# Prologue of the graph-attention kernel: a third staging buffer for the first mask tiles, and the waits on their stores to DRAM

A Trainium2 kernel in raw Bass, reviewed for correctness before it was run.

## The reference

~~~python
import numpy as np
import jax
import jax.numpy as jnp
def _softmax(x, axis=-1):
    return jax.nn.softmax(x, axis=axis)
def _gelu(x):
    return jax.nn.gelu(x, approximate=True)
def _silu(x):
    return jax.nn.silu(x)
def _sigmoid(x):
    return jax.nn.sigmoid(x)
def _layernorm(x, axis=-1, eps=1e-05):
    m = jnp.mean(x, axis=axis, keepdims=True)
    v = jnp.var(x, axis=axis, keepdims=True)
    return (x - m) / jnp.sqrt(v + eps)
def _scatter_add(tgt, idx, src, axis=0):
    return tgt.at[idx].add(src)
def _segment_sum(src, seg, n):
    return jax.ops.segment_sum(src, seg, n)
kernel_name = 'mk_adj_resnorm_d1_adj_r2_cd0312'
def setup_inputs(seed: int=0):
    np.random.seed(seed)
    _w = jnp.asarray
    def _rec_inputs():
        import jax
        import jax.numpy as jnp
        _gk = jax.random.key(seed)
        x = -0.000929 + 1 * jax.random.normal(jax.random.fold_in(_gk, 1), (2048, 256), jnp.float32)
        _a = jax.random.bernoulli(jax.random.fold_in(_gk, 2), 0.00390625, (2048, 2048))
        _af = _a.astype(jnp.float32)
        _af = _af * jax.random.uniform(jax.random.fold_in(_gk, 3), (2048, 2048), jnp.float32, 0.05, 5.22011)
        adj = _af
        return (x, adj)
    x, adj = _rec_inputs()
    def _L0_gnn_setup():
        import jax, jax.numpy as jnp
        import numpy as np
        N = 1024
        HID = 256
        H = 8
        key = jax.random.key(seed)
        ks = jax.random.split(key, 8)
        x = jax.random.normal(ks[0], (N, HID), dtype=jnp.float32)
        sp = jax.random.normal(ks[1], (N, N), dtype=jnp.float32)
        zero_mask = jax.random.uniform(ks[2], (N, N)) < 0.2
        spatial_encoding = jnp.where(zero_mask, 0.0, sp)
        edge_encoding = jax.random.normal(ks[3], (N, N), dtype=jnp.float32)
        s = 1.0 / np.sqrt(HID)
        Wq = jax.random.normal(ks[4], (HID, HID * H), dtype=jnp.float32) * s
        Wk = jax.random.normal(ks[5], (HID, HID * H), dtype=jnp.float32) * s
        Wv = jax.random.normal(ks[6], (HID, HID * H), dtype=jnp.float32) * s
        Wout = jax.random.normal(ks[7], (HID * H, HID), dtype=jnp.float32) * (1.0 / np.sqrt(HID * H))
        return {'x': x, 'spatial_encoding': spatial_encoding, 'edge_encoding': edge_encoding, 'Wq': Wq, 'Wk': Wk, 'Wv': Wv, 'Wout': Wout}
    _L0_gnn_all = _L0_gnn_setup()
    _L0_gnn_in = {k: v for k, v in _L0_gnn_all.items() if k in ('Wq', 'Wk', 'Wv', 'Wout')}
    del _L0_gnn_all
    return {'x': x, 'adj': adj, 'L0_gnn_Wq': _L0_gnn_in['Wq'], 'L0_gnn_Wk': _L0_gnn_in['Wk'], 'L0_gnn_Wv': _L0_gnn_in['Wv'], 'L0_gnn_Wout': _L0_gnn_in['Wout']}
def reference(x, adj, L0_gnn_Wq, L0_gnn_Wk, L0_gnn_Wv, L0_gnn_Wout):
    import jax
    import jax.numpy as jnp
    def _L0_gnn_ref(x, spatial_encoding, edge_encoding, Wq, Wk, Wv, Wout):
        import jax, jax.numpy as jnp
        import numpy as np
        N = 1024
        HID = 256
        H = 8
        n, d = x.shape
        h = Wq.shape[1] // d
        scale = d ** (-0.5)
        q = (x @ Wq).reshape(h, n, d)
        k = (x @ Wk).reshape(h, n, d)
        v = (x @ Wv).reshape(h, n, d)
        a = jnp.einsum('hnd,hmd->hnm', q, k) * scale
        a = a + spatial_encoding + edge_encoding
        mask = spatial_encoding == 0.0
        a = jnp.where(mask, -1000000.0, a)
        a = jax.nn.softmax(a, axis=-1)
        a = jnp.where(mask, 0.0, a)
        out = jnp.einsum('hnm,hmd->hnd', a, v)
        out = out.transpose(1, 0, 2).reshape(n, h * d)
        return out @ Wout
    x = _layernorm(x + _L0_gnn_ref(x, adj, adj, L0_gnn_Wq, L0_gnn_Wk, L0_gnn_Wv, L0_gnn_Wout), axis=-1)
    return x
_drawn_inputs = setup_inputs
def setup_inputs(seed=0):
    import zlib
    import numpy as np
    out = dict(_drawn_inputs(seed))
    spreads = {}
    factors = {}
    for name, (base, spread) in spreads.items():
        noise = np.random.default_rng([zlib.crc32(name.encode()), seed]).standard_normal(out[name].shape)
        drawn = base * np.exp(spread * noise) if base else spread * noise
        out[name] = jnp.asarray(drawn.astype(out[name].dtype))
    for name, factor in factors.items():
        out[name] = (out[name] * factor).astype(out[name].dtype)
    return out
~~~

## The kernel before

This version passed the check below.

~~~python
from contextlib import ExitStack
import concourse.bass as bass
from concourse import mybir
F32 = mybir.dt.float32
F32R = mybir.dt.float32r
ALU = mybir.AluOpType
ACT = mybir.ActivationFunctionType
AX_X = mybir.AxisListType.X
P = 128
BANK = 512
HI, LO = 0, 1
BIG = 2.0 ** 100
FLOOR = -1.0e6
NO_FLOOR = -(2.0 ** 120)
LOWEST = -3.0e38
EPS = 1e-5
def columns(w, c, size):
    return w.rearrange("(k p) n -> p k n", p=P)[:, :, bass.ds(c * size, size)]
def graph_attention_layernorm(nc, x, adj, wq, wk, wv, wout, out):
    N, D = x.shape
    H = wq.shape[1] // D
    C = N // (N // H)
    R = N // H
    KC = D // P
    HALVES = R // P
    TILES = C * HALVES
    BANKS = N // BANK
    TPB = BANK // P
    SCALE = float(D) ** -0.5
    assert C == H and KC == 2 and HALVES == 2 and BANKS == 4 and BANK == KC * R
    with ExitStack() as ctx:
        def sem(name):
            return ctx.enter_context(nc.semaphore(name))
        def sbuf(name, shape, dt=F32, where=ctx):
            return where.enter_context(nc.sbuf_tensor(name, shape, dt))
        m_dram = nc.dram_tensor("m_dram", [TILES, P, N], F32, kind="Internal").ap()
        y_acc = sbuf("y_acc", [P, TILES, D])
        ident = sbuf("ident", [P, P])
        k0 = sbuf("k0", [P, 2, KC, N], F32R)
        v0 = sbuf("v0", [P, TILES, 2, D], F32R)
        q_split = sbuf("q_split", [P, 2, KC, R], F32R)
        vt_split = sbuf("vt_split", [P, 2, KC, R], F32R)
        w_split = {n: sbuf(n, [P, 2, KC, D], F32R) for n in ("w_q", "w_k", "w_v")}
        before = ExitStack()
        raw_x, raw_wout = [], None
        for what in ("x0", "x1", "wout"):
            sbuf("high_of_" + what, [P, KC, D], where=before)
            raw_wout = sbuf("raw_" + what, [P, KC, D], where=before)
            raw_x.append(raw_wout)
        raw_x.pop()
        before.close()
        xt = [sbuf(f"xt{par}", [P, 2, KC, D], F32R) for par in range(2)]
        w_out = sbuf("w_out", [P, 2, KC, D], F32R)
        raw = {n: sbuf("raw_" + n, [P, KC, D]) for n in ("w_q", "w_k", "w_v")}
        m_sb = sbuf("m_sb", [P, BANKS, BANK])
        t_p = sbuf("t_p", [P, N])
        zero_mark = sbuf("zero_mark", [P, BANK], mybir.dt.uint8)
        small = sbuf("small", [P, 160])
        taken = [0]
        def part_of_small(n):
            taken[0] += n
            return small[:, taken[0] - n:taken[0]]
        bank_max = part_of_small(BANKS + 1)
        neg_max, row_sum, floor_exp, denom, rdenom = (part_of_small(1) for _ in range(5))
        chunk_count = part_of_small(BANKS)
        count = part_of_small(TILES)
        no_mask = part_of_small(TILES + 1)
        bn = part_of_small(6)
        mean_var = part_of_small(2 * TILES).rearrange("p (t s) -> p t s", s=2)
        var_eps, std, rstd, newton = (part_of_small(TILES) for _ in range(4))
        bank = [ctx.enter_context(nc.psum_tensor(f"bank{b}", [P, BANK], F32)) for b in range(8)]
        score_bank, pt_bank, y_bank, proj_bank = bank[0:4], bank[4:6], bank[6], bank[7]
        x_loaded, xt_turned, xt_hi, xt_lo = sem("x_loaded"), sem("xt_turned"), sem("xt_hi"), sem("xt_lo")
        wout_loaded, wout_hi, wout_lo = sem("wout_loaded"), sem("wout_hi"), sem("wout_lo")
        y_init = sem("y_init")
        m_loaded = [sem(f"m_loaded{b}") for b in range(BANKS)]
        q_done, k_done, vt_done, v_done = sem("q_done"), sem("k_done"), sem("vt_done"), sem("v_done")
        q_hi, k_hi, vt_hi, v_hi = sem("q_hi"), sem("k_hi"), sem("vt_hi"), sem("v_hi")
        q_lo, k_lo, vt_lo, v_lo = sem("q_lo"), sem("k_lo"), sem("vt_lo"), sem("v_lo")
        scores_done, scored = sem("scores_done"), sem("scored")
        w_hi = {n: sem("hi_" + n) for n in raw}
        w_lo = {n: sem("lo_" + n) for n in raw}
        raw_loaded = {n: sem("loaded_raw_" + n) for n in raw}
        adj_loaded = [sem(f"adj_loaded{i}") for i in range(BANKS)]
        marked, m_chunk, counted, m_stored = sem("marked"), sem("m_chunk"), sem("counted"), sem("m_stored")
        floor_copied, max_ready, exp_done, floor_done = (sem("floor_copied"), sem("max_ready"), sem("exp_done"),
                                                         sem("floor_done"))
        denom_ready, rdenom_ready = sem("denom_ready"), sem("rdenom_ready")
        floors_ready = sem("floors_ready")
        turned, pt_hi, pt_lo = sem("turned"), sem("pt_hi"), sem("pt_lo")
        y_done, y_half, y_added = sem("y_done"), sem("y_half"), sem("y_added")
        adj_rows = adj.rearrange("(f p c) j -> c f p j", f=HALVES, c=C)
        x_tokens = x.rearrange("(f p c) e -> f p c e", f=HALVES, c=C)
        out_tokens = out.rearrange("(f p c) e -> f p c e", f=HALVES, c=C)
        y_tokens = y_acc[:].rearrange("p (c f) e -> p f c e", f=HALVES)
        TERMS = [(a, b, k) for k in range(KC) for a, b in ((HI, HI), (HI, LO), (LO, HI))]
        def project(dst, left, right):
            for o in range(2):
                for i, (a, b, k) in enumerate(TERMS):
                    mm = nc.tensor.matmul(dst[:, o * R:(o + 1) * R], left[:, a, k, o * P:(o + 1) * P],
                                          right[:, b, k, :], start=(i == 0), stop=(i == len(TERMS) - 1))
            return mm
        def scores(k_both, f, b):
            for i, (a, kk, k) in enumerate(TERMS):
                mm = nc.tensor.matmul(score_bank[b][:], q_split[:, a, k, f * P:(f + 1) * P],
                                      k_both[:, kk, k, b * BANK:(b + 1) * BANK],
                                      start=(i == 0), stop=(i == len(TERMS) - 1))
            mm.then_inc(scores_done, 1)
        def turn_x(pe, par, bank_of_x, loads):
            pe.wait_ge(x_loaded, loads)
            for kc in range(KC):
                for f in range(HALVES):
                    mm = nc.tensor.transpose(bank_of_x[:, kc * R + f * P:kc * R + (f + 1) * P],
                                             raw_x[par][:, f, kc * P:(kc + 1) * P], ident[:])
            mm.then_inc(xt_turned, 1)
        def hi_of(act, done, value, dst, src, hi_sem, scale=1.0):
            act.wait_ge(done, value)
            nc.scalar.activation(dst, src, ACT.Copy, scale=scale).then_inc(hi_sem, 1)
        def exp_tile(act, value):
            act.wait_ge(max_ready, value)
            nc.scalar.activation(t_p[:], t_p[:], ACT.Exp, bias=neg_max, scale=1.0,
                                 accum_out=row_sum).then_inc(exp_done, 1)
            nc.scalar.activation(floor_exp, bank_max[:, BANKS:BANKS + 1], ACT.Exp, bias=neg_max,
                                 scale=1.0).then_inc(floor_done, 1)
        def hi_w(act, name, src, loads_sem, loads, used, uses):
            act.wait_ge(loads_sem, loads)
            if uses is not None:
                act.wait_ge(used, uses)
            nc.scalar.activation(w_split[name][:, HI], src, ACT.Copy).then_inc(w_hi[name], 1)
        def hi_wout(act, pieces):
            act.wait_ge(wout_loaded, pieces * 16)
            nc.scalar.activation(w_out[:, HI], raw_wout[:], ACT.Copy).then_inc(wout_hi, 1)
        def lo_w(pool, name, src, value):
            pool.wait_ge(w_hi[name], value)
            nc.gpsimd.tensor_tensor(w_split[name][:, LO], src, w_split[name][:, HI].bitcast(F32),
                                    ALU.subtract).then_inc(w_lo[name], 1)
        def lo_wout(pool, value):
            pool.wait_ge(wout_hi, value)
            nc.gpsimd.tensor_tensor(w_out[:, LO], raw_wout[:], w_out[:, HI].bitcast(F32),
                                    ALU.subtract).then_inc(wout_lo, 1)
        def lo_of(dve, hi_sem, value, dst, hi, src, lo_sem, scale=None):
            dve.wait_ge(hi_sem, value)
            if scale is None:
                ins = nc.vector.tensor_tensor(dst, src, hi.bitcast(F32), ALU.subtract)
            else:
                ins = nc.vector.scalar_tensor_tensor(out=dst, in0=src, scalar=scale, in1=hi.bitcast(F32),
                                                     op0=ALU.mult, op1=ALU.subtract)
            ins.then_inc(lo_sem, 1)
        def score(b, tile):
            if b == 0:
                nc.vector.tensor_scalar(bank_max[:, BANKS:BANKS + 1], no_mask[:, bass.ds(tile, 1)], FLOOR, None,
                                        ALU.add).then_inc(floor_copied, 1)
            nc.vector.tensor_tensor_reduce(out=t_p[:, b * BANK:(b + 1) * BANK], in0=score_bank[b][:],
                                           in1=m_sb[:, b, :], scale=2.0, scalar=LOWEST, op0=ALU.add,
                                           op1=ALU.max, accum_out=bank_max[:, b:b + 1]).then_inc(scored, 1)
        def row_max(dve, value, floors):
            dve.wait_ge(floor_copied, floors)
            dve.wait_ge(scored, value)
            nc.vector.tensor_reduce(neg_max, bank_max, AX_X, ALU.max, negate=True).then_inc(max_ready, 1)
        def build_chunk(dve, v, q):
            rows = BANK // C
            goal = m_sb[:].rearrange("p b k -> p (b k)") if isinstance(v, int) and v == 0 else m_build[:]
            s4 = v * BANKS if isinstance(v, int) else dve.snap(v * BANKS)
            dve.wait_ge(adj_loaded[q], v * 16 + 16)
            if not (isinstance(v, int) and v == 0 and q == 0):
                dve.wait_ge(m_chunk, s4 + q if q else s4)
            nc.vector.tensor_scalar(zero_mark[:], adj_chunk[q][:], 0.0, None, ALU.is_equal, ALU.add,
                                    accum_out=chunk_count[:, q:q + 1]).then_inc(marked, 1)
            dve.wait_ge(marked, s4 + (q + 1))
            if q == 0 and not (isinstance(v, int) and v <= 1):
                dve.wait_ge(m_stored, v * 16)
            nc.vector.scalar_tensor_tensor(
                out=goal.rearrange("p (c r) -> p c r", c=C)[:, :, q * rows:(q + 1) * rows],
                in0=zero_mark[:].rearrange("p (r c) -> p c r", c=C), scalar=-BIG,
                in1=adj_chunk[q][:].rearrange("p (r c) -> p c r", c=C),
                op0=ALU.mult, op1=ALU.add).then_inc(m_chunk, 1)
            if q == BANKS - 1:
                nc.vector.tensor_reduce(count[:, bass.ds(v, 1)], chunk_count, AX_X, ALU.add).then_inc(counted, 1)
                dve.wait_ge(counted, v + 1)
                nc.vector.tensor_scalar(no_mask[:, bass.ds(v, 1)], count[:, bass.ds(v, 1)], 0.0, NO_FLOOR,
                                        ALU.is_equal, ALU.mult).then_inc(floors_ready, 1)
        def k_part(k_both, part, c):
            return k_both[:, part, :, bass.ds(c * R, R)]
        def v_part(v_both, part, c):
            return v_both[:, bass.ds(c * HALVES, HALVES), part, :]
        def halves(bank_ap):
            return bank_ap[:].rearrange("p (o r) -> p o r", o=2)
        def rows_of(w, h):
            return w[bass.ds(h * R, R), :].rearrange("(a p) e -> p a e", p=P)
        def load_x(sp, par, h):
            sp.dma_start(raw_x[par][:], rows_of(x, h)).then_inc(x_loaded, 16)
        def load_wout(sp, h):
            sp.dma_start(raw_wout[:], rows_of(wout, h)).then_inc(wout_loaded, 16)
        def load_raw(sp, name, c):
            w = {"w_q": wq, "w_k": wk, "w_v": wv}[name]
            sp.dma_start(raw[name][:], columns(w, c, D)).then_inc(raw_loaded[name], 16)
        def load_adj(sp, q, c, f):
            sp.dma_start(adj_chunk[q][:], adj_rows[c, f][:, q * BANK:(q + 1) * BANK]).then_inc(adj_loaded[q], 16)
        def store_m(sp, tile):
            made = m_sb[:].rearrange("p b k -> p (b k)") if isinstance(tile, int) and tile == 0 else m_build[:]
            sp.dma_start(m_dram[tile], made).then_inc(m_stored, 16)
        def load_m(sp, b, tile):
            sp.dma_start(m_sb[:, b, :], m_dram[tile][:, b * BANK:(b + 1) * BANK]).then_inc(m_loaded[b], 16)
        early = ExitStack()
        places, adj_chunk = [], []
        def place():
            places.append(sbuf(f"place{len(places)}", [P, KC, D], where=early))
        for row in range(2 * KC):
            for _ in range(N // BANK - 1):
                place()
            adj_chunk.append(sbuf(f"adj_chunk{row}", [P, BANK], where=early))
        for _ in range(TILES - BANKS):
            place()
        m_build = sbuf("m_build", [P, N], where=early)
        early.close()
        k1 = sbuf("k1", [P, 2, KC, N], F32R)
        v1 = sbuf("v1", [P, TILES, 2, D], F32R)
        PT_SLOTS = 2
        pt = [sbuf(f"pt_{'hl'[part]}", [P, PT_SLOTS, BANK], F32R) for part in (HI, LO)]
        EARLY_TILES = 4
        early_w = {("w_v", c): places[2 * c] for c in range(C)}
        early_w.update({("w_k", c): places[2 * c + 1] for c in range(C)})
        early_w["w_q", 0] = places[2 * C]
        early_loaded = {key: sem("loaded_early_%s%d" % key) for key in early_w}
        ident_ready, ident_filled, no_mask_copied = sem("ident_ready"), sem("ident_filled"), sem("no_mask_copied")
        w_src = {"w_k": wk, "w_q": wq, "w_v": wv}
        k_bank, vt_banks, x_banks, v_bank = score_bank[0], pt_bank, score_bank[1:3], proj_bank
        with nc.Block() as block:
            @block.sync
            def _(sp):
                def load_early(name, c):
                    sp.dma_start(early_w[name, c][:], columns(w_src[name], c, D)).then_inc(early_loaded[name, c], 16)
                load_x(sp, 0, 0)
                load_early("w_v", 0)
                load_early("w_k", 0)
                load_wout(sp, 0)
                load_early("w_v", 1)
                for q in range(BANKS // 2):
                    load_adj(sp, q, 0, 0)
                load_early("w_k", 1)
                sp.wait_ge(x_loaded, 16)
                load_x(sp, 1, 1)
                for q in range(BANKS // 2, BANKS):
                    load_adj(sp, q, 0, 0)
                for c in range(2, C):
                    load_early("w_v", c)
                    load_early("w_k", c)
                load_early("w_q", 0)
                load_raw(sp, "w_q", 1)
                load_raw(sp, "w_k", 0)
                load_raw(sp, "w_v", 0)
                for t in range(EARLY_TILES):
                    for q in range(BANKS):
                        sp.wait_ge(m_chunk, t * BANKS + q + 1)
                        load_adj(sp, q, (t + 1) // 2, (t + 1) % 2)
                    store_m(sp, t)
                sp.wait_ge(v_done, C)
                load_wout(sp, 1)
                sp.wait_ge(m_stored, 16 * 2)
                for b in range(BANKS):
                    sp.wait_ge(scored, b + 1)
                    load_m(sp, b, 1)
                for f in range(HALVES):
                    sp.dma_start(y_tokens[:, f], x_tokens[f]).then_inc(y_init, 16)
            @block.gpsimd
            def _(pool):
                nc.gpsimd.memset(t_p[:, 0:P], 1.0).then_inc(ident_filled, 1)
                pool.wait_ge(ident_filled, 1)
                nc.gpsimd.affine_select(out=ident[:], in_=t_p[:, 0:P], compare_op=ALU.is_equal, fill=0.0, base=0,
                                        pattern=[[-1, P]], channel_multiplier=1).then_inc(ident_ready, 1)
                lo_w(pool, "w_v", early_w["w_v", 0][:], 1)
                lo_w(pool, "w_k", early_w["w_k", 0][:], 1)
                lo_w(pool, "w_v", early_w["w_v", 1][:], 2)
                lo_wout(pool, 1)
                for c in range(1, C):
                    lo_w(pool, "w_k", early_w["w_k", c][:], c + 1)
                    if c + 1 < C:
                        lo_w(pool, "w_v", early_w["w_v", c + 1][:], c + 2)
                lo_w(pool, "w_q", early_w["w_q", 0][:], 1)
            @block.scalar
            def _(act):
                def hi_early(name, c, used):
                    hi_w(act, name, early_w[name, c][:], early_loaded[name, c], 16, used, c if c else None)
                def hi_x(c):
                    hi_of(act, xt_turned, c + 1, xt[c][:, HI], halves(x_banks[c]), xt_hi)
                hi_x(0)
                hi_early("w_v", 0, vt_done)
                hi_early("w_k", 0, k_done)
                hi_early("w_v", 1, vt_done)
                hi_of(act, vt_done, 1, vt_split[:, HI], halves(vt_banks[0]), vt_hi)
                hi_wout(act, 1)
                for c in range(C):
                    hi_of(act, k_done, c + 1, k_part(k0, HI, c), halves(k_bank), k_hi)
                    if c + 1 < C:
                        hi_early("w_k", c + 1, k_done)
                    if c + 2 < C:
                        hi_early("w_v", c + 2, vt_done)
                    act.wait_ge(v_done, c + 1)
                    if c + 1 < C:
                        hi_of(act, vt_done, c + 2, vt_split[:, HI], halves(vt_banks[(c + 1) % 2]), vt_hi)
                    hi_of(act, v_done, c + 1, v_part(v0, HI, c), halves(v_bank), v_hi)
                    if c == 1:
                        hi_x(1)
                    if c == C - 2:
                        hi_early("w_q", 0, q_done)
                hi_of(act, q_done, 1, q_split[:, HI], halves(y_bank), q_hi, SCALE / 2)
                exp_tile(act, 1)
            @block.vector
            def _(dve):
                def lo_x(c):
                    lo_of(dve, xt_hi, c + 1, xt[c][:, LO], xt[c][:, HI], halves(x_banks[c]), xt_lo)
                lo_x(0)
                lo_of(dve, vt_hi, 1, vt_split[:, LO], vt_split[:, HI], halves(vt_banks[0]), vt_lo)
                for c in range(C):
                    lo_of(dve, k_hi, c + 1, k_part(k0, LO, c), k_part(k0, HI, c), halves(k_bank), k_lo)
                    build_chunk(dve, c // 2, 2 * (c % 2))
                    if c + 1 < C:
                        lo_of(dve, vt_hi, c + 2, vt_split[:, LO], vt_split[:, HI], halves(vt_banks[(c + 1) % 2]), vt_lo)
                    lo_of(dve, v_hi, c + 1, v_part(v0, LO, c), v_part(v0, HI, c), halves(v_bank), v_lo)
                    if c == 1:
                        lo_x(1)
                    if c == C - 1:
                        lo_of(dve, q_hi, 1, q_split[:, LO], q_split[:, HI], halves(y_bank), y_added, SCALE / 2)
                    build_chunk(dve, c // 2, 2 * (c % 2) + 1)
                nc.vector.tensor_copy(no_mask[:, TILES:TILES + 1], no_mask[:, 0:1]).then_inc(no_mask_copied, 1)
                for b in range(BANKS):
                    dve.wait_ge(scores_done, b + 1)
                    score(b, 0)
                row_max(dve, BANKS, 1)
            @block.tensor
            def _(pe):
                def early_vt(c):
                    pe.wait_ge(w_lo["w_v"], c + 1)
                    if c >= 2:
                        pe.wait_ge(vt_lo, c - 1)
                    project(vt_banks[c % 2], w_split["w_v"], xt[0]).then_inc(vt_done, 1)
                pe.wait_ge(ident_ready, 1)
                turn_x(pe, 0, x_banks[0], 16)
                pe.wait_ge(xt_lo, 1)
                early_vt(0)
                for c in range(C):
                    pe.wait_ge(w_lo["w_k"], c + 1)
                    if c >= 1:
                        pe.wait_ge(k_lo, c)
                    project(k_bank, w_split["w_k"], xt[0]).then_inc(k_done, 1)
                    if c + 1 < C:
                        early_vt(c + 1)
                    if c == 0:
                        pe.wait_ge(wout_lo, 1)
                    if c == C - 1:
                        pe.wait_ge(w_lo["w_q"], 1)
                        project(y_bank, w_split["w_q"], xt[0]).then_inc(q_done, 1)
                    pe.wait_ge(vt_lo, c + 1)
                    if c >= 1:
                        pe.wait_ge(v_lo, c)
                    project(v_bank, vt_split, w_out).then_inc(v_done, 1)
                    if c == 1:
                        turn_x(pe, 1, x_banks[1], 32)
                pe.wait_ge(k_lo, C)
                pe.wait_ge(xt_lo, 2)
                pe.wait_ge(y_added, 1)
                for b in range(BANKS):
                    scores(k0, 0, b)
        k_split, v_split = [k0, k1], [v0, v1]
        bn_ready, mv_ready, ln_var, ln_std = sem("bn_ready"), sem("mv_ready"), sem("ln_var"), sem("ln_std")
        ln_step, normed, stored = sem("ln_step"), sem("normed"), sem("stored")
        BUILD_BLOCKS = (TILES - EARLY_TILES) // HALVES
        def at(eng, value):
            return value if isinstance(value, int) else eng.snap(value)
        def heads(eng, block_steps, unroll_last=False):
            def one_head(par, h, has_next, more_x):
                block_steps(par, h, 0, has_next, more_x, False)
                with eng.Fori(1, C - 1) as c:
                    block_steps(par, h, c, has_next, more_x, False)
                block_steps(par, h, C - 1, has_next, more_x, False)
            block_steps(0, 0, 0, True, True, True)
            with eng.Fori(1, BUILD_BLOCKS) as c:
                block_steps(0, 0, c, True, True, True)
            for c in range(BUILD_BLOCKS, C):
                block_steps(0, 0, c, True, True, False)
            with eng.Fori(0, (H - 3) // 2) as pair:
                for par in (1, 0):
                    one_head(par, eng.snap(pair * 2 + (2 - par)), True, True)
            one_head(1, H - 3, True, True)
            one_head(0, H - 2, True, False)
            if unroll_last:
                for c in range(C):
                    block_steps(1, H - 1, c, False, False, False)
            else:
                one_head(1, H - 1, False, False)
        def place_of(eng, h, c):
            if isinstance(h, int):
                n = h * C + c if isinstance(c, int) else eng.snap(c + h * C)
            else:
                n = eng.snap(h * C + c)
            return n, isinstance(c, int) and c == 0, isinstance(c, int) and c == C - 1
        with nc.Block() as block:
            @block.sync
            def _(sp):
                def build_loads(c, f, more_adj):
                    v = c * 2 + (EARLY_TILES + f)
                    for q in range(BANKS):
                        sp.wait_ge(m_chunk, v * BANKS + (q + 1))
                        if more_adj or f == 0:
                            load_adj(sp, q, c + (EARLY_TILES // 2 + f), 1 - f)
                    sp.wait_ge(m_stored, v * 16)
                    store_m(sp, v)
                def block_steps(par, h, c, has_next, more_x, builds, more_adj=True):
                    n, opens, closes = place_of(sp, h, c)
                    s4 = at(sp, n * 8)
                    if isinstance(h, int) and h == 0 and isinstance(c, int) and c == C - 2:
                        sp.wait_ge(m_stored, 16 * TILES)
                    for f in range(HALVES):
                        if has_next or not closes:
                            first = at(sp, s4 + (4 * f + 5))
                            for b in range(BANKS):
                                sp.wait_ge(scored, first + b)
                                load_m(sp, b, f if closes else c * 2 + (f + 2))
                        if f == 0:
                            if has_next or not (isinstance(c, int) and c >= C - 2):
                                sp.wait_ge(w_lo["w_q"], n + 2)
                                load_raw(sp, "w_q", (c + 2) % C if isinstance(c, int) else c + 2)
                            if has_next and (more_x or not closes):
                                for name in ("w_k", "w_v"):
                                    sp.wait_ge(w_lo[name], n + (C + 1))
                                    load_raw(sp, name, (c + 1) % C if isinstance(c, int) else c + 1)
                            if more_x and isinstance(c, int) and c == C - 2:
                                sp.wait_ge(q_done, n + 2)
                                load_x(sp, par, h + 2)
                        if builds:
                            build_loads(c, f, more_adj)
                    if more_x and closes:
                        sp.wait_ge(v_done, n + (C + 1))
                        load_wout(sp, h + 2)
                def one_head(par, h, has_next, more_x):
                    with sp.Fori(0, C - 2) as c:
                        block_steps(par, h, c, has_next, more_x, False)
                    for c in range(C - 2, C):
                        block_steps(par, h, c, has_next, more_x, False)
                with sp.Fori(0, BUILD_BLOCKS - 1) as c:
                    block_steps(0, 0, c, True, True, True)
                block_steps(0, 0, BUILD_BLOCKS - 1, True, True, True, more_adj=False)
                for c in range(BUILD_BLOCKS, C):
                    block_steps(0, 0, c, True, True, False)
                with sp.Fori(0, (H - 3) // 2) as pair:
                    for par in (1, 0):
                        one_head(par, sp.snap(pair * 2 + (2 - par)), True, True)
                one_head(1, H - 3, True, True)
                one_head(0, H - 2, True, False)
                one_head(1, H - 1, False, False)
                for c in range(0, C, 2):
                    sp.wait_ge(normed, HALVES * (c + 2))
                    for f in range(HALVES):
                        sp.dma_start(out_tokens[f][:, c:c + 2], y_tokens[:, f, c:c + 2]).then_inc(stored, 16)
                sp.wait_ge(stored, 16 * TILES // 2)
            @block.tensor
            def _(pe):
                def turn(g):
                    for j in range(TPB):
                        mm = nc.tensor.transpose(pt_bank[g % 2][:, j * P:(j + 1) * P],
                                                 t_p[:, (TPB * g + j) * P:(TPB * g + j + 1) * P], ident[:])
                    mm.then_inc(turned, 1)
                def values(par, g, tiles=range(TPB)):
                    for j in tiles:
                        v = v_split[par][:, TPB * g + j]
                        hi_v = (y_bank[:], pt[HI][:, g % PT_SLOTS, j * P:(j + 1) * P], v.rearrange("p s d -> p (s d)"))
                        lo_v = (y_bank[:, 0:D], pt[LO][:, g % PT_SLOTS, j * P:(j + 1) * P], v[:, HI])
                        if g == 0 and j == 0:
                            nc.tensor.matmul(*hi_v, start=True, stop=False)
                            mm = nc.tensor.matmul(*lo_v, start=False, stop=False)
                        else:
                            nc.tensor.matmul(*lo_v, start=False, stop=False)
                            mm = nc.tensor.matmul(*hi_v, start=False, stop=(g == BANKS - 1 and j == TPB - 1))
                    return mm
                def step(par, f, h, n, has_next, more_x, opens, closes):
                    s4 = at(pe, n * 8 + 4 * f)
                    s1 = n * 2 + f
                    has_scores = has_next or not (closes and f == 1)
                    has_q = f == 0 and (has_next or not closes)
                    for g in range(BANKS):
                        if g == 0:
                            pe.wait_ge(exp_done, s1 + 1)
                        turn(g)
                        if has_scores:
                            if g == 0 and f == 1:
                                pe.wait_ge(q_lo, n + 1)
                                if closes:
                                    pe.wait_ge(k_lo, n + (C + 1))
                            pe.wait_ge(scored, s4 + (g + 1))
                            scores(k_split[1 - par if closes and f == 1 else par], 1 - f, g)
                        if g == 1:
                            pe.wait_ge(pt_lo, s4 + 1)
                            pe.wait_ge(y_added, s1 + 1)
                            if f == 0:
                                pe.wait_ge(v_lo, n + C if has_next else H * C)
                            if f == 0 and closes and more_x:
                                turn_x(pe, par, proj_bank, h * 16 + 48)
                            values(par, 0)
                            if has_next and f == 1:
                                pe.wait_ge(w_lo["w_v"], n + (C + 1))
                                pe.wait_ge(k_lo, n + (C + 1))
                                project(proj_bank, w_split["w_v"], xt[1 - par]).then_inc(vt_done, 1)
                        if g == 2:
                            pe.wait_ge(pt_lo, s4 + 2)
                            values(par, 1)
                    if has_q:
                        pe.wait_ge(w_lo["w_q"], n + 2)
                        if closes and more_x:
                            pe.wait_ge(xt_lo, h + 3)
                        if not has_next:
                            pe.wait_ge(q_lo, n)
                        project(proj_bank, w_split["w_q"], xt[1 - par if closes else par]).then_inc(q_done, 1)
                    pe.wait_ge(pt_lo, s4 + 3)
                    values(par, 2)
                    if f == 0:
                        pe.wait_ge(pt_lo, s4 + 4)
                        values(par, 3, range(TPB // 2))
                    if has_next and f == 0:
                        pe.wait_ge(w_lo["w_k"], n + (C + 1))
                        pe.wait_ge(q_lo, n + 1)
                        project(proj_bank, w_split["w_k"], xt[1 - par]).then_inc(k_done, 1)
                    if has_next and f == 1:
                        pe.wait_ge(vt_lo, n + (C + 1))
                        if opens:
                            pe.wait_ge(wout_lo, h + 2)
                        project(proj_bank, vt_split, w_out).then_inc(v_done, 1)
                    if f == 1:
                        pe.wait_ge(pt_lo, s4 + 4)
                    values(par, 3, range(TPB // 2 if f == 0 else 0, TPB)).then_inc(y_done, 1)
                def block_steps(par, h, c, has_next, more_x, builds):
                    n, opens, closes = place_of(pe, h, c)
                    for f in range(HALVES):
                        step(par, f, h, n, has_next, more_x, opens, closes)
                heads(pe, block_steps)
            @block.gpsimd
            def _(pool):
                def block_steps(par, h, c, has_next, more_x, builds):
                    n, opens, closes = place_of(pool, h, c)
                    if has_next or not closes:
                        lo_w(pool, "w_q", raw["w_q"][:], n + 2)
                    if has_next:
                        lo_w(pool, "w_k", raw["w_k"][:], n + (C + 1))
                        lo_w(pool, "w_v", raw["w_v"][:], n + (C + 1))
                    if has_next and opens:
                        lo_wout(pool, h + 2)
                heads(pool, block_steps)
            @block.scalar
            def _(act):
                def block_steps(par, h, c, has_next, more_x, builds):
                    n, opens, closes = place_of(act, h, c)
                    def hi_next(name, used, uses):
                        hi_w(act, name, raw[name][:], raw_loaded[name], n * 16 + 16, used, uses)
                    for f in range(HALVES):
                        s4 = at(act, n * 8 + 4 * f)
                        for g in range(BANKS):
                            hi_of(act, turned, s4 + (g + 1), pt[HI][:, g % PT_SLOTS, :], pt_bank[g % 2][:], pt_hi)
                            if f == 0:
                                if g == 0 and (has_next or not closes):
                                    hi_next("w_q", q_done, n + 1)
                                if g == 1 and has_next:
                                    hi_next("w_k", k_done, n + C)
                                if g == 2 and has_next:
                                    hi_next("w_v", vt_done, n + C)
                                if g == 1 and closes and more_x:
                                    hi_of(act, xt_turned, h + 3, xt[par][:, HI], halves(proj_bank), xt_hi)
                                if g == 3 and opens and has_next:
                                    hi_wout(act, h + 2)
                            if g == 1 and f == 1 and has_next:
                                hi_of(act, vt_done, n + (C + 1), vt_split[:, HI], halves(proj_bank), vt_hi)
                        if f == 0 and (has_next or not closes):
                            hi_of(act, q_done, n + 2, q_split[:, HI], halves(proj_bank), q_hi, SCALE / 2)
                        if has_next or not (closes and f == 1):
                            exp_tile(act, n * 2 + (f + 2))
                        if has_next and f == 0:
                            hi_of(act, k_done, n + (C + 1), k_part(k_split[1 - par], HI, c), halves(proj_bank), k_hi)
                        if has_next and f == 1:
                            hi_of(act, v_done, n + (C + 1), v_part(v_split[1 - par], HI, c), halves(proj_bank), v_hi)
                heads(act, block_steps)
                act.wait_ge(ln_var, 1)
                nc.scalar.activation(std, var_eps, ACT.Sqrt).then_inc(ln_std, 1)
            @block.vector
            def _(dve):
                def step(par, f, h, n, c, has_next, more_x, builds, opens, closes):
                    s4 = at(dve, n * 8 + 4 * f)
                    s1 = at(dve, n * 2 + f)
                    has_scores = has_next or not (closes and f == 1)
                    for g in range(BANKS):
                        if has_scores:
                            dve.wait_ge(scores_done, s4 + (5 + g))
                            dve.wait_ge(m_loaded[g], s1 * 16 + 16)
                        lo_of(dve, pt_hi, s4 + (g + 1), pt[LO][:, g % PT_SLOTS, :], pt[HI][:, g % PT_SLOTS, :],
                              pt_bank[g % 2][:], pt_lo)
                        if has_scores:
                            score(g, c * HALVES + (f + 1))
                        if g == 0:
                            dve.wait_ge(exp_done, s1 + 1)
                            dve.wait_ge(floor_done, s1 + 1)
                            nc.vector.scalar_tensor_tensor(out=denom, in0=floor_exp,
                                                           scalar=count[:, bass.ds(c * HALVES + f, 1)], in1=row_sum,
                                                           op0=ALU.mult, op1=ALU.add).then_inc(denom_ready, 1)
                            dve.wait_ge(denom_ready, s1 + 1)
                            nc.vector.reciprocal(rdenom, denom).then_inc(rdenom_ready, 1)
                        if builds and g == 2:
                            v = dve.snap(c * HALVES + (f + EARLY_TILES))
                            build_chunk(dve, v, 0)
                        if g == 1 and f == 0 and closes and more_x:
                            lo_of(dve, xt_hi, h + 3, xt[par][:, LO], xt[par][:, HI], halves(proj_bank), xt_lo)
                        if g == 1 and f == 1 and has_next:
                            lo_of(dve, vt_hi, n + (C + 1), vt_split[:, LO], vt_split[:, HI],
                                  halves(proj_bank), vt_lo)
                    if has_scores:
                        row_max(dve, s4 + 8, s1 + 2)
                    if f == 0 and (has_next or not closes):
                        lo_of(dve, q_hi, n + 2, q_split[:, LO], q_split[:, HI], halves(proj_bank), q_lo, SCALE / 2)
                    if builds:
                        build_chunk(dve, v, 1)
                        build_chunk(dve, v, 2)
                    if has_next and f == 0:
                        lo_of(dve, k_hi, n + (C + 1), k_part(k_split[1 - par], LO, c), k_part(k_split[1 - par], HI, c),
                              halves(proj_bank), k_lo)
                    if has_next and f == 1:
                        lo_of(dve, v_hi, n + (C + 1), v_part(v_split[1 - par], LO, c), v_part(v_split[1 - par], HI, c),
                              halves(proj_bank), v_lo)
                    if builds:
                        build_chunk(dve, v, 3)
                    tile = c * HALVES + f
                    y = y_acc[:, tile, :] if isinstance(tile, int) else \
                        y_acc[:, bass.ds(tile, 1), :].rearrange("p a d -> p (a d)")
                    if isinstance(h, int) and h == 0 and opens:
                        dve.wait_ge(y_init, 32)
                    dve.wait_ge(y_done, s1 + 1)
                    dve.wait_ge(rdenom_ready, s1 + 1)
                    nc.vector.scalar_tensor_tensor(out=y, in0=y_bank[:, 0:D], scalar=rdenom, in1=y,
                                                   op0=ALU.mult, op1=ALU.add).then_inc(y_half, 1)
                    dve.wait_ge(y_half, s1 + 1)
                    nc.vector.scalar_tensor_tensor(out=y, in0=y_bank[:, D:2 * D], scalar=rdenom, in1=y,
                                                   op0=ALU.mult, op1=ALU.add).then_inc(y_added, 1)
                    if not has_next:
                        dve.wait_ge(y_added, s1 + 2)
                        nc.vector.bn_stats(bn, y).then_inc(bn_ready, 1)
                        tile = c * HALVES + f
                        dve.wait_ge(bn_ready, tile + 1)
                        nc.vector.bn_aggr(mean_var[:, tile, :], bn).then_inc(mv_ready, 1)
                def block_steps(par, h, c, has_next, more_x, builds):
                    n, opens, closes = place_of(dve, h, c)
                    for f in range(HALVES):
                        step(par, f, h, n, c, has_next, more_x, builds, opens, closes)
                heads(dve, block_steps, unroll_last=True)
                dve.wait_ge(mv_ready, TILES)
                nc.vector.tensor_scalar(var_eps, mean_var[:, :, 1], EPS, None, ALU.add).then_inc(ln_var, 1)
                dve.wait_ge(ln_std, 1)
                nc.vector.reciprocal(rstd, std).then_inc(ln_step, 1)
                dve.wait_ge(ln_step, 1)
                nc.vector.tensor_tensor(newton, rstd, rstd, ALU.mult).then_inc(ln_step, 1)
                dve.wait_ge(ln_step, 2)
                nc.vector.tensor_tensor(std, newton, var_eps, ALU.mult).then_inc(ln_step, 1)
                dve.wait_ge(ln_step, 3)
                nc.vector.tensor_scalar(newton, std, -0.5, 1.5, ALU.mult, ALU.add).then_inc(ln_step, 1)
                dve.wait_ge(ln_step, 4)
                nc.vector.tensor_tensor(var_eps, newton, rstd, ALU.mult).then_inc(ln_step, 1)
                dve.wait_ge(ln_step, 5)
                inv = var_eps
                for t in range(TILES):
                    nc.vector.tensor_scalar(y_acc[:, t, :], y_acc[:, t, :], mean_var[:, t, 0:1], inv[:, t:t + 1],
                                            ALU.subtract, ALU.mult).then_inc(normed, 1)
_INS = ["x", "adj", "L0_gnn_Wq", "L0_gnn_Wk", "L0_gnn_Wv", "L0_gnn_Wout"]
def kernel(**inputs):
    import numpy as _np
    import concourse.bacc as _bacc
    from concourse.bass_utils import run_bass_kernel_spmd as _run
    nc = _bacc.Bacc("TRN2", target_bir_lowering=False, num_devices=1)
    arrays, args = {}, []
    for name in _INS:
        a = _np.ascontiguousarray(inputs[name])
        arrays[f"in_{name}_dram"] = a
        args.append(nc.dram_tensor(f"in_{name}_dram", a.shape, mybir.dt.from_np(a.dtype), kind="ExternalInput").ap())
    args.append(nc.dram_tensor("out_0_dram", inputs["x"].shape, F32, kind="ExternalOutput").ap())
    graph_attention_layernorm(nc, *args)
    r = _run(nc, [arrays], core_ids=[0])
    return r.results[0]["out_0_dram"]
~~~

## The change

The prologue builds the first four mask tiles on VectorE and stores each to `m_dram` while the first head's projections run. The change lets tile 2 be built in `t_p`, which is idle until the first scores, so that `m_build` need not be drained before tile 2 starts. Tile 3 returns to `m_build` once tiles 0 and 1 are counted as stored. The first scores wait for three stores before they overwrite `t_p`.

~~~diff
--- before.py
+++ after.py
@@ -156,22 +156,26 @@
         def row_max(dve, value, floors):
             dve.wait_ge(floor_copied, floors)
             dve.wait_ge(scored, value)
             nc.vector.tensor_reduce(neg_max, bank_max, AX_X, ALU.max, negate=True).then_inc(max_ready, 1)
+        def m_made(v):
+            first = {0: m_sb[:].rearrange("p b k -> p (b k)"), 2: t_p[:]}
+            return first.get(v, m_build[:]) if isinstance(v, int) else m_build[:]
         def build_chunk(dve, v, q):
             rows = BANK // C
-            goal = m_sb[:].rearrange("p b k -> p (b k)") if isinstance(v, int) and v == 0 else m_build[:]
             s4 = v * BANKS if isinstance(v, int) else dve.snap(v * BANKS)
             dve.wait_ge(adj_loaded[q], v * 16 + 16)
             if not (isinstance(v, int) and v == 0 and q == 0):
                 dve.wait_ge(m_chunk, s4 + q if q else s4)
             nc.vector.tensor_scalar(zero_mark[:], adj_chunk[q][:], 0.0, None, ALU.is_equal, ALU.add,
                                     accum_out=chunk_count[:, q:q + 1]).then_inc(marked, 1)
             dve.wait_ge(marked, s4 + (q + 1))
-            if q == 0 and not (isinstance(v, int) and v <= 1):
+            if q == 0 and isinstance(v, int) and v == 3:
+                dve.wait_ge(m_stored, 16 * 2)
+            if q == 0 and not (isinstance(v, int) and v <= 3):
                 dve.wait_ge(m_stored, v * 16)
             nc.vector.scalar_tensor_tensor(
-                out=goal.rearrange("p (c r) -> p c r", c=C)[:, :, q * rows:(q + 1) * rows],
+                out=m_made(v).rearrange("p (c r) -> p c r", c=C)[:, :, q * rows:(q + 1) * rows],
                 in0=zero_mark[:].rearrange("p (r c) -> p c r", c=C), scalar=-BIG,
                 in1=adj_chunk[q][:].rearrange("p (r c) -> p c r", c=C),
                 op0=ALU.mult, op1=ALU.add).then_inc(m_chunk, 1)
             if q == BANKS - 1:
@@ -196,10 +200,9 @@
             sp.dma_start(raw[name][:], columns(w, c, D)).then_inc(raw_loaded[name], 16)
         def load_adj(sp, q, c, f):
             sp.dma_start(adj_chunk[q][:], adj_rows[c, f][:, q * BANK:(q + 1) * BANK]).then_inc(adj_loaded[q], 16)
         def store_m(sp, tile):
-            made = m_sb[:].rearrange("p b k -> p (b k)") if isinstance(tile, int) and tile == 0 else m_build[:]
-            sp.dma_start(m_dram[tile], made).then_inc(m_stored, 16)
+            sp.dma_start(m_dram[tile], m_made(tile)).then_inc(m_stored, 16)
         def load_m(sp, b, tile):
             sp.dma_start(m_sb[:, b, :], m_dram[tile][:, b * BANK:(b + 1) * BANK]).then_inc(m_loaded[b], 16)
         early = ExitStack()
         places, adj_chunk = [], []
@@ -322,8 +325,9 @@
                     if c == C - 1:
                         lo_of(dve, q_hi, 1, q_split[:, LO], q_split[:, HI], halves(y_bank), y_added, SCALE / 2)
                     build_chunk(dve, c // 2, 2 * (c % 2) + 1)
                 nc.vector.tensor_copy(no_mask[:, TILES:TILES + 1], no_mask[:, 0:1]).then_inc(no_mask_copied, 1)
+                dve.wait_ge(m_stored, 16 * 3)
                 for b in range(BANKS):
                     dve.wait_ge(scores_done, b + 1)
                     score(b, 0)
                 row_max(dve, BANKS, 1)
~~~

## The check

The check is the build for the chip, then a run in the instruction-level simulator with its race detector on. The run must end, and the outputs must be finite and agree with the reference within bounds. The ways it can end:

A. it passes
B. a data race: two accesses to the same memory (SBUF, PSUM or DRAM) that nothing orders, a PSUM bank conflict among them
C. a semaphore race: a wait that different increments can meet, or an increment or clear that is not ordered with a wait and can change what the wait sees
D. deadlock or hang: instructions wait on each other for ever, whether the build finds the cycle, the simulator stops, or the run times out
E. NaN or inf turns up in an output or on the way
F. wrong values: finite, but they differ from the reference by more than the check allows
G. a read of memory that was never written or still holds another tile's data, or an access out of bounds
H. the build refuses the kernel: no space, an operand or instruction that the hardware rules do not allow, or a check of the builder such as low-precision accumulation
I. the chip stops the program with an error

## The review, before the run

**What moved.** `m_made(v)` sends tile 0 to `m_sb`, tile 2 to `t_p`, and every other tile to `m_build`. Loop values are not ints, or are at least 4, so they still get `m_build`. `store_m` uses the same function, so source and target agree. Each view is [P, N], and `m_build` is bound before any call.

**`t_p` against its earlier use.** GpSimd fills `t_p[:, 0:P]`, and `affine_select` reads it. The chain `ident_ready`, `xt_turned`, `xt_hi` reaches VectorE at `lo_x(0)`, long before tile 2 is built at c = 4. Safe.

**`t_p` and `m_build` as targets on VectorE.** Chunk order is held by `dve.wait_ge(m_chunk, ...)`, as before. Safe.

**Progress.** Store 2 needs only `m_chunk` 12. VectorE's wait for 48 needs stores 0 to 2, all issued without help from anything after that wait. There is no cycle.

**Counting `m_stored`.** This is the doubtful place. All stores share one semaphore, and each adds 16. SP issues store t once `m_chunk` reaches 4(t+1), and the early loop has no wait on `m_stored`.

Before the change, tile 2 waited for 32, and store 2 could not be issued until tile 2 was built. So 32 could only mean stores 0 and 1 in full. Tile 3 likewise waited for 48 before store 3 could exist. Every threshold was the total of all stores issued so far, on VectorE.

Now tile 2 has no `m_stored` wait. VectorE finishes it, `m_chunk` reaches 12, and SP may issue store 2. At c = 6 VectorE runs `dve.wait_ge(m_stored, 16 * 2)`. Nothing orders that wait before store 2, and SP does not wait for store 1 before it issues store 2.

Up to 48 increments are therefore possible against a threshold of 32. Stores 0 and 2, or a mixture such as 16 + 10 + 6, also meet it by number alone. The Trainium skill's DMA page says that two DMAs in flight on one semaphore can fill each other's count, and that one issuing queue does not make completion FIFO. By its count alone the wait does not prove that store 1 has finished reading `m_build`, which tile 3 then overwrites.

The same doubt about the count arises at `dve.wait_ge(m_stored, 16 * 3)`. Tile 3's last chunk has already raised `m_chunk` to 16, so store 3 may be in flight. Then 48 does not prove that store 2 has left `t_p` before `score(0, 0)` writes it.

The unchanged `sp.wait_ge(m_stored, 16 * 2)` ahead of `load_m(sp, b, 1)` deserves a look too. It used to follow VectorE's exact wait for 48. Now stores 2 and 3 may both be outstanding when tile 1 is read from `m_dram`.

In likely timing store 1 ends well before c = 6, so values may come out right. A detector that looks at order rather than luck should still object. The rest of the kernel avoids this pattern. `sp.wait_ge(x_loaded, 16)` precedes the second `load_x`, the early weights have one semaphore each, and `y_init` and `stored` are awaited only at their totals.

**Later waits.** Tile 4 waits for 64 on both VectorE and SP. That is the total of four stores, so the count is exact again from there on.

**Numerics, space, operands.** Arithmetic and allocations are unchanged. The tile 2 scatter into `t_p` uses the same access pattern as into `m_build`. All of tile 2 is written before its store, so no unwritten bytes are read.

**Least trusted place:** the wait for 32 before tile 3, then the wait for 48 before the first scores.

Chances: A 15%, B 13%, C 67%, D 1%, E 1%, F 1%, G 1%, H 1%, I 0%.

Forecast: C

## The result

The version failed with a semaphore race.

~~~text
SemaphoreRace: SP (I-115) increments semaphore 142:m_stored from 48 to 64 and is not ordered after DVE (I-437)'s wait for it >= 48, which can be met by SP (I-106) (incremented it to 48) and also by this update: on hardware the wait may pass after either.
~~~

## The repair

A later version passed the same check. Against the failing version:

~~~diff
--- before.py
+++ after.py
@@ -256,6 +256,8 @@
                     for q in range(BANKS):
                         sp.wait_ge(m_chunk, t * BANKS + q + 1)
                         load_adj(sp, q, (t + 1) // 2, (t + 1) % 2)
+                    if t:
+                        sp.wait_ge(m_stored, 16 * t)
                     store_m(sp, t)
                 sp.wait_ge(v_done, C)
                 load_wout(sp, 1)
~~~

## Why

**The counts.** Every mask-tile store adds 16 to `m_stored`, so stores 0 to 3 carry it to 16, 32, 48 and 64. The early loop on SP issues store t after `sp.wait_ge(m_chunk, t * BANKS + q + 1)` for q = 0 to 3. In the failing version that loop has no wait on `m_stored`.

**The two instructions.** The tool's I-115 takes the semaphore from 48 to 64, so it is the fourth store, tile 3. I-106 took it to 48, so it is store 2. The gap of nine fits one trip of the loop: four waits, four `load_adj` and the store. On VectorE only one wait on `m_stored` for 48 is left: the new `dve.wait_ge(m_stored, 16 * 3)` before the scores. That is I-437.

**The order of events.**
1. VectorE builds the last chunk of tile 3 and raises `m_chunk` to 16.
2. SP sees 16 and issues `load_adj` and store 3.
3. VectorE finishes the floor arithmetic and the `tensor_copy`, then waits for 48.

Steps 2 and 3 both follow step 1, but nothing orders them with each other. Store 3 may already be adding its 16 while VectorE waits. The value 48 can then include increments of store 3 in place of some of store 2's, and the wait no longer shows that store 2 has finished reading `t_p`. The next VectorE writer, `score(0, 0)`, overwrites `t_p`.

**Why the version before was clean.** There `build_chunk` for tile 3 waited for 48 before its first mask write. Store 3 could start only after `m_chunk` 16, which came after that wait. Each of VectorE's thresholds was the total of all stores that could have been issued by then. The change moved the 48 wait behind the event that releases store 3. It also let store 2 be released before VectorE's wait for 32.

**The repair.** `sp.wait_ge(m_stored, 16 * t)` stands before `store_m(sp, t)`, so store 3 cannot start until the count has reached 48, and store 2 not until 32. VectorE's wait may still pass before or after store 3 lands. Either way, a count of 48 means that stores 0 to 2 are complete.

That is a cure and not a silencing, because the threshold again proves what it is used for. It covers the wait for 32 before tile 3, and the later `sp.wait_ge(m_stored, 16 * 2)` before `load_m` becomes redundant. The steady-state code already had this form: `sp.wait_ge(m_stored, v * 16)` before `store_m(sp, v)`.

`if t:` merely skips a wait for 0. The trip with t = 1 looks unneeded: no VectorE wait uses 16, and the version before passed with stores 0 and 1 free to overlap. A loop that waits only for t >= 2 was not run.

**Not settled.** The message names only the wait for 48. Why the wait for 32 was not named first, and whether it alone would be refused, is not shown. The repair covers both at once and so does not separate them.

## On a chip

It could do harm on a chip: some engines' increments for store 3 could make up the 48 while another engine is still reading `t_p` for store 2, and `score(0, 0)` would then corrupt tile 2 in `m_dram`. That rests on the Trainium skill's page "DMA: Bandwidth & Descriptors", which reports stale data on trn2 when two DMAs in flight shared one semaphore. No chip run of this kernel is shown, and store 2 has a long head start, so the harm may be rare.

## The review in hindsight

The forecast was right. The deciding step was to ask which stores can be in flight at each threshold, and to see that "Every threshold was the total of all stores issued so far" had stopped being true of VectorE's waits.

The review put the wait for 32 first and the wait for 48 second. The tool named the latter, on the grounds the review gave: "Tile 3's last chunk has already raised `m_chunk` to 16, so store 3 may be in flight."

One example goes too far: "Stores 0 and 2, or a mixture such as 16 + 10 + 6, also meet it." All the stores are 128-partition transfers on SP's queue, so by the DMA page each uses the same 16 engines, and an engine's increment lands only after its earlier writes. All of store 2's increments with none of store 1's is then not possible on a chip. Nor is the mixture here, since VectorE has first waited for `adj_loaded[0]` at 64, a load that SP issued behind store 1; a mixture of stores 2 and 3 at the wait for 48 is possible, and it is enough for the argument.

## What to carry to other kernels

When several DMAs share one semaphore, a wait for 16·k proves that the first k are done only if transfer k+1 cannot start until the count has reached 16·k. If a change removes or moves a wait on a consumer, list which producer events that wait used to hold back, since it may have been the only thing spacing the transfers. In the repair here, a wait on the issuing engine for the full count so far, before each new transfer, made the counts exact again; in another kernel, check that for each 16·k that a consumer waits for, transfer k+1 cannot start until the count has reached 16·k.
